# A change to a kernel

A Trainium2 kernel in raw Bass. Each change is traced through the code before it is run; then its result is given, and at the end why.

## The inputs

The reference program's inputs, by name, type and shape:

~~~text
r_dense: float32 [2048, 13]
r_sparse_idx: int32 [2048, 26]
L0_rec_emb_tables: float32 [26, 12500, 64]
L0_rec_dw1: float32 [13, 64]
L0_rec_db1: float32 [64]
L0_rec_dw2: float32 [64, 64]
L0_rec_db2: float32 [64]
L0_rec_ow1: float32 [2079, 512]
L0_rec_ob1: float32 [512]
L0_rec_ow2: float32 [512, 256]
L0_rec_ob2: float32 [256]
L0_rec_ow3: float32 [256, 128]
L0_rec_ob3: float32 [128]
L0_rec_ow4: float32 [128, 1]
L0_rec_ob4: float32 [1]
~~~

## The kernel

This version passes the check below.

~~~python
from contextlib import ExitStack
import numpy as np
import concourse.bass as bass
from concourse import mybir
F32 = mybir.dt.float32
I32 = mybir.dt.int32
U32 = mybir.dt.uint32
ALU = mybir.AluOpType
ACT = mybir.ActivationFunctionType
P = 128
GROUPS = [(0, 4), (4, 8), (8, 12), (12, 13)]
HALVES = [(0, 8), (8, 13)]
BATCH = 4
def kernel_body(
    nc: bass.Bass,
    dense_t: bass.AP,
    idx: bass.AP,
    first: bass.AP,
    table: bass.AP,
    dw1: bass.AP,
    dw2: bass.AP,
    ow1: bass.AP,
    ow1_pairs: bass.AP,
    ow2: bass.AP,
    ow3: bass.AP,
    ow4: bass.AP,
    biases: bass.AP,
    ident: bass.AP,
    out: bass.AP,
    V: int,
):
    ND, B = dense_t.shape
    D = dw1.shape[1]
    H1, H2, H3 = ow1.shape[1], ow2.shape[1], ow3.shape[1]
    TILES = B // P
    NF = idx.shape[2]
    NP = NF // 2
    SLOTS = NF + 1
    NDELTA = (SLOTS - 1) // 2
    NPAIR = SLOTS * NDELTA
    QUAD = 32
    PC = 3
    PR = ow1_pairs.shape[0] // PC
    M1, M2 = H1 // P, H2 // P
    CHUNK = 512
    RING = 4
    NG = len(GROUPS)
    N = BATCH * P
    BATCHES = TILES // BATCH
    SETS = P // QUAD
    HALF = QUAD // 2
    GCOLS = SETS * SLOTS
    assert PR * PC >= NPAIR + 1 and PR <= P and 2 * D == P and H3 == P and H1 == CHUNK and GROUPS[-1][1] == NP
    with ExitStack() as ctx:
        def sb(name, shape, dt=F32):
            return ctx.enter_context(nc.sbuf_tensor(name, shape, dt))
        def psum(name, shape):
            return ctx.enter_context(nc.psum_tensor(name, shape, F32))
        def sem(name):
            return ctx.enter_context(nc.semaphore(name))
        tr_ps = psum("tr_ps", [P, 2, CHUNK])
        gram_ps = psum("gram_ps", [P, SETS, CHUNK])
        l1_ps = psum("l1_ps", [P, CHUNK])
        top_ps = psum("top_ps", [P, CHUNK])
        first_sb = sb("first_sb", [P, 2, NF], I32)
        idx_raw = sb("idx_raw", [P, TILES, NF], I32)
        wrap = sb("wrap", [P, TILES, NF])
        idx_f = sb("idx_f", [P, TILES, NF])
        rows = sb("rows", [P, TILES, NF], U32)
        emb = sb("emb", [P, RING, NP, 2 * D])
        feat = [sb(f"feat{i}", [P, NP, P]) for i in range(3)]
        slots = [sb(f"slots{i}", [D, QUAD, SETS, QUAD]) for i in range(2)]
        gram_c = sb("gram_c", [P, QUAD, SLOTS])
        gram_b = sb("gram_b", [P, SLOTS + NDELTA, QUAD])
        pairs_b = sb("pairs_b", [P, PC * PR])
        pairs = sb("pairs", [PR, PC, P])
        dense_sb = sb("dense_sb", [ND, B])
        dense_h = sb("dense_h", [D, B])
        dense_e = sb("dense_e", [D, B])
        dw1_sb = sb("dw1_sb", [ND, D])
        dw2_sb = sb("dw2_sb", [D, D])
        w1_sb = sb("w1_sb", [P, NP, H1])
        w1d_sb = sb("w1d_sb", [D, H1])
        w1p_sb = sb("w1p_sb", [PR, PC, H1])
        w2_sb = sb("w2_sb", [P, M1, H2])
        w3_sb = sb("w3_sb", [P, M2, H3])
        w4_sb = sb("w4_sb", [P, 1])
        bias_sb = sb("bias_sb", [P, 6])
        ident_sb = sb("ident_sb", [P, P])
        h1 = sb("h1", [P, H1])
        h1t = [sb(f"h1t{i}", [P, M1, N]) for i in range(2)]
        h2 = sb("h2", [P, M2, N])
        h3 = sb("h3", [P, N])
        y = sb("y", [1, B])
        OB2, OB3, DB1, DB2, OB4 = 0, M2, M2 + 1, M2 + 2, M2 + 3
        first_in = sem("first_in")
        idx_in = sem("idx_in")
        dense_w_in = sem("dense_w_in")
        ident_in = sem("ident_in")
        w1_in = [sem(f"w1_in{n}") for n in range(NG)]
        w1x_in = sem("w1x_in")
        w234_in = sem("w234_in")
        gathered = [[sem(f"gathered{r}_{n}") for n in range(NG)] for r in range(RING)]
        out_stored = sem("out_stored")
        idx_step = sem("idx_step")
        rows_in = sem("rows_in")
        consts_in = sem("consts_in")
        dense1_done = sem("dense1_done")
        dense2_done = sem("dense2_done")
        dense_h_ready = sem("dense_h_ready")
        dense_e_ready = sem("dense_e_ready")
        transposed = sem("transposed")
        feat_act = sem("feat_act")
        feat_dve = sem("feat_dve")
        dense_slot = sem("dense_slot")
        slots_act = sem("slots_act")
        slots_dve = sem("slots_dve")
        gram_done = sem("gram_done")
        gram_act = sem("gram_act")
        gram_dve = sem("gram_dve")
        gram_turned = sem("gram_turned")
        gram_ext = sem("gram_ext")
        pairs_picked = sem("pairs_picked")
        pairs_turned = sem("pairs_turned")
        pairs_in = sem("pairs_in")
        l1_done = sem("l1_done")
        h1_ready = sem("h1_ready")
        h1_turned = sem("h1_turned")
        h1t_ready = sem("h1t_ready")
        l2_done = sem("l2_done")
        h2_act = sem("h2_act")
        h2_dve = sem("h2_dve")
        l3_done = sem("l3_done")
        h3_ready = sem("h3_ready")
        l4_done = sem("l4_done")
        y_ready = sem("y_ready")
        w1_dram = ow1[D:D + NP * P, :].rearrange("(k p) n -> p k n", p=P)
        block = ctx.enter_context(nc.Block())
        LAST = TILES + BATCH + 3
        def stage(t):
            b, s = divmod(t - BATCH - 2, BATCH)
            return (b, s) if 0 <= b < BATCHES else (None, None)
        @block.sync
        def _(sp):
            sp.dma_start(first_sb[:], first).then_inc(first_in, 16)
            sp.dma_start(ident_sb[:], ident).then_inc(ident_in, 16)
            for n, (a, b) in enumerate(GROUPS):
                sp.dma_start(w1_sb[:, a:b, :], w1_dram[:, a:b, :]).then_inc(w1_in[n], 16)
            sp.dma_start(w1d_sb[:], ow1[0:D, :]).then_inc(w1x_in, 16)
            sp.dma_start(w1p_sb[:], ow1_pairs.rearrange("(c r) n -> r c n", r=PR)).then_inc(w1x_in, 16)
            sp.dma_start(w2_sb[:], ow2.rearrange("(k p) n -> p k n", p=P)).then_inc(w234_in, 16)
            sp.dma_start(w3_sb[:], ow3.rearrange("(k p) n -> p k n", p=P)).then_inc(w234_in, 16)
            sp.dma_start(w4_sb[:], ow4).then_inc(w234_in, 16)
            sp.wait_ge(y_ready, BATCHES)
            sp.dma_start(out.rearrange("b o -> o b"), y[:]).then_inc(out_stored, 16)
            sp.wait_ge(out_stored, 16)
        @block.gpsimd
        def _(pool):
            for t in range(TILES):
                pool.wait_ge(rows_in, min(t, 1) + 1)
                if t >= 1:
                    pool.wait_ge(transposed, (t - 1) * NG + 2)
                for n, (a, b) in enumerate(GROUPS):
                    for c in range(2 * a, 2 * b):
                        pool.indirect_dma_start(
                            out=emb[:, t % RING, c // 2, c % 2 * D:(c % 2 + 1) * D], out_offset=None, in_=table,
                            in_offset=bass.IndirectOffsetOnAxis(ap=rows[:, t, c:c + 1], axis=0),
                        ).then_inc(gathered[t % RING][n], 16)
        @block.vector
        def _(dve):
            step = 0
            for a, b in ((0, 1), (1, TILES)):
                if a == 0:
                    dve.wait_ge(first_in, 16)
                    r = first_sb[:, 1:2, :]
                else:
                    dve.wait_ge(idx_in, 16)
                    r = idx_raw[:, a:b, :]
                w, f = wrap[:, a:b, :], idx_f[:, a:b, :]
                base = first_sb[:, 0:1, :].to_broadcast([P, b - a, NF])
                nc.vector.tensor_scalar(w, r, 0.0, float(V), ALU.is_lt, ALU.mult).then_inc(idx_step, 1)
                dve.wait_ge(idx_step, step + 1)
                nc.vector.scalar_tensor_tensor(out=f, in0=r, scalar=float(-V), in1=w,
                                               op0=ALU.max, op1=ALU.add).then_inc(idx_step, 1)
                dve.wait_ge(idx_step, step + 2)
                nc.vector.scalar_tensor_tensor(out=rows[:, a:b, :], in0=f, scalar=float(V - 1), in1=base,
                                               op0=ALU.min, op1=ALU.add).then_inc(rows_in, 1)
                step += 2
            for i in range(2):
                nc.vector.memset(slots[i][:, :, :, SLOTS:QUAD], 0.0).then_inc(consts_in, 1)
            nc.vector.memset(pairs_b[:, NPAIR:NPAIR + 1], 1.0).then_inc(consts_in, 1)
            nc.vector.memset(pairs_b[:, NPAIR + 1:PC * PR], 0.0).then_inc(consts_in, 1)
            dve.wait_ge(dense_w_in, 4 * 16)
            def evac_features(t, n):
                a, b = GROUPS[n]
                src = tr_ps[:, n % 2, 0:(b - a) * P].rearrange("p (k c) -> p k c", c=P)
                dve.wait_ge(transposed, t * NG + n + 1)
                nc.vector.tensor_copy(feat[t % 3][:, a:b, :], src).then_inc(feat_dve, 1)
            def odd_slots(t, h):
                a, b = HALVES[h]
                src = feat[t % 3][D:P, a:b, :].rearrange("p k (c i) -> p i c k", i=QUAD)
                dve.wait_ge(feat_act, 2 * t + h + 1)
                dve.wait_ge(feat_dve, 2 * t + h + 1)
                nc.vector.tensor_copy(slots[t % 2][:, :, :, NP + a:NP + b], src).then_inc(slots_dve, 1)
            def pairs_copy(t):
                dve.wait_ge(pairs_turned, t + 1)
                nc.vector.tensor_copy(pairs[:], tr_ps[0:PR, 0, 0:PC * P].rearrange(
                    "p (c b) -> p c b", b=P)).then_inc(pairs_in, 1)
            def hidden1_turn(t):
                dve.wait_ge(h1_turned, t + 1)
                c = t % BATCH * P
                nc.vector.tensor_copy(h1t[t // BATCH % 2][:, :, c:c + P],
                                      top_ps[:].rearrange("p (m b) -> p m b", b=P)).then_inc(h1t_ready, 1)
            def gram_copies(t, half):
                dve.wait_ge(gram_done, 2 * t + half + 1)
                for q in (2, 3):
                    src = gram_ps[q * QUAD:(q + 1) * QUAD, :, q * SLOTS:q * SLOTS + (SETS - 1) * GCOLS + SLOTS]
                    src = bass.AP(tensor=src.tensor, offset=src.offset,
                                  ap=[src.ap[0], [CHUNK, SETS], [GCOLS, SETS], [1, SLOTS]])
                    last = nc.vector.tensor_copy(
                        gram_c[q * QUAD:(q + 1) * QUAD, half * HALF:(half + 1) * HALF, :].rearrange(
                            "p (k r) g -> p k r g", r=SETS), src)
                last.then_inc(gram_dve, 1)
            def turn_gram(t):
                dve.wait_ge(gram_act, 2 * t + 2)
                dve.wait_ge(gram_dve, 2 * t + 2)
                nc.vector.transpose(gram_b[:, 0:SLOTS, :],
                                    gram_c[:].rearrange("p i g -> p g i")).then_inc(gram_turned, 1)
            def hidden2(b):
                dve.wait_ge(l2_done, b * M2 + 2)
                nc.vector.tensor_scalar(h2[:, 1, :], top_ps[:], bias_sb[:, OB2 + 1:OB2 + 2], 0.0,
                                        ALU.add, ALU.max).then_inc(h2_dve, 1)
            for t in range(LAST):
                if stage(t - 1)[1] == 1:
                    hidden2(stage(t - 1)[0])
                if 2 <= t < TILES + 2:
                    gram_copies(t - 2, 1)
                if t < TILES:
                    evac_features(t, 1)
                if 2 <= t < TILES + 2:
                    turn_gram(t - 2)
                if t < TILES:
                    evac_features(t, 3)
                if 3 <= t < TILES + 3:
                    hidden1_turn(t - 3)
                if 2 <= t < TILES + 2:
                    pairs_copy(t - 2)
                if 1 <= t < TILES + 1:
                    gram_copies(t - 1, 0)
                if t < TILES:
                    odd_slots(t, 0)
                    odd_slots(t, 1)
        @block.scalar
        def _(act):
            act.dma_start(idx_raw[:], idx).then_inc(idx_in, 16)
            act.dma_start(bias_sb[:], biases).then_inc(dense_w_in, 16)
            act.dma_start(dense_sb[:], dense_t).then_inc(dense_w_in, 16)
            act.dma_start(dw1_sb[:], dw1).then_inc(dense_w_in, 16)
            act.dma_start(dw2_sb[:], dw2).then_inc(dense_w_in, 16)
            act.wait_ge(dense_w_in, 4 * 16)
            for c in range(B // CHUNK):
                cols = slice(c * CHUNK, (c + 1) * CHUNK)
                act.wait_ge(dense1_done, c + 1)
                nc.scalar.activation(dense_h[:, cols], gram_ps[0:D, c, :], ACT.Relu,
                                     bias=bias_sb[0:D, DB1:DB1 + 1]).then_inc(dense_h_ready, 1)
            for c in range(B // CHUNK):
                cols = slice(c * CHUNK, (c + 1) * CHUNK)
                act.wait_ge(dense2_done, c + 1)
                nc.scalar.activation(dense_e[:, cols], gram_ps[0:D, c, :], ACT.Relu,
                                     bias=bias_sb[0:D, DB2:DB2 + 1]).then_inc(dense_e_ready, 1)
            act.wait_ge(dense_e_ready, B // CHUNK)
            def evac_features(t, n):
                a, b = GROUPS[n]
                src = tr_ps[:, n % 2, 0:(b - a) * P].rearrange("p (k c) -> p k c", c=P)
                act.wait_ge(transposed, t * NG + n + 1)
                nc.scalar.copy(feat[t % 3][:, a:b, :], src).then_inc(feat_act, 1)
            def even_slots(t, h):
                a, b = HALVES[h]
                src = feat[t % 3][0:D, a:b, :].rearrange("p k (c i) -> p i c k", i=QUAD)
                act.wait_ge(feat_act, 2 * t + h + 1)
                act.wait_ge(feat_dve, 2 * t + h + 1)
                nc.scalar.copy(slots[t % 2][:, :, :, a:b], src).then_inc(slots_act, 1)
            def gram_copies(t, half):
                act.wait_ge(gram_done, 2 * t + half + 1)
                for q in (0, 1):
                    src = gram_ps[q * QUAD:(q + 1) * QUAD, :, q * SLOTS:q * SLOTS + (SETS - 1) * GCOLS + SLOTS]
                    src = bass.AP(tensor=src.tensor, offset=src.offset,
                                  ap=[src.ap[0], [CHUNK, SETS], [GCOLS, SETS], [1, SLOTS]])
                    last = nc.scalar.copy(
                        gram_c[q * QUAD:(q + 1) * QUAD, half * HALF:(half + 1) * HALF, :].rearrange(
                            "p (k r) g -> p k r g", r=SETS), src)
                last.then_inc(gram_act, 1)
            def pick_pairs(t):
                act.wait_ge(gram_turned, t + 1)
                nc.scalar.copy(gram_b[:, SLOTS:SLOTS + NDELTA, SLOTS - NDELTA:SLOTS],
                               gram_b[:, 0:NDELTA, SLOTS - NDELTA:SLOTS]).then_inc(gram_ext, 1)
                act.wait_ge(gram_ext, t + 1)
                flat = gram_b[:].rearrange("p g f -> p (g f)")
                src = bass.AP(tensor=flat.tensor, offset=flat.offset + QUAD,
                              ap=[flat.ap[0], [QUAD + 1, SLOTS], [QUAD, NDELTA]])
                nc.scalar.copy(pairs_b[:, 0:NPAIR].rearrange("p (s d) -> p s d", d=NDELTA), src).then_inc(
                    pairs_picked, 1)
            def hidden1(t):
                act.wait_ge(l1_done, t + 1)
                nc.scalar.activation(h1[:], l1_ps[:], ACT.Relu).then_inc(h1_ready, 1)
            def hidden2(b):
                act.wait_ge(l2_done, b * M2 + 1)
                nc.scalar.activation(h2[:, 0, :], top_ps[:], ACT.Relu,
                                     bias=bias_sb[:, OB2:OB2 + 1]).then_inc(h2_act, 1)
            def hidden3(b):
                act.wait_ge(l3_done, b + 1)
                nc.scalar.activation(h3[:], top_ps[:], ACT.Relu,
                                     bias=bias_sb[:, OB3:OB3 + 1]).then_inc(h3_ready, 1)
            def result(b):
                act.wait_ge(l4_done, b + 1)
                nc.scalar.activation(y[0:1, b * N:(b + 1) * N], top_ps[0:1, :], ACT.Identity,
                                     bias=bias_sb[0:1, OB4:OB4 + 1]).then_inc(y_ready, 1)
            def dense_slots(t):
                nc.scalar.copy(slots[t % 2][:, :, :, NF], dense_e[:, t * P:(t + 1) * P].rearrange(
                    "p (c i) -> p i c", i=QUAD)).then_inc(dense_slot, 1)
            for t in range(LAST):
                if 3 <= t < TILES + 3:
                    hidden1(t - 3)
                b, s = stage(t - 1)
                if s == 0:
                    hidden2(b)
                elif s == 2:
                    hidden3(b)
                elif s == 3:
                    result(b)
                if 2 <= t < TILES + 2:
                    gram_copies(t - 2, 1)
                if t < TILES:
                    evac_features(t, 0)
                    evac_features(t, 2)
                if 2 <= t < TILES + 2:
                    pick_pairs(t - 2)
                if 1 <= t < TILES + 1:
                    gram_copies(t - 1, 0)
                if t < TILES:
                    dense_slots(t)
                    even_slots(t, 0)
                    even_slots(t, 1)
        @block.tensor
        def _(pe):
            pe.wait_ge(dense_w_in, 4 * 16)
            for c in range(B // CHUNK):
                nc.tensor.matmul(gram_ps[0:D, c, :], dw1_sb[:], dense_sb[:, c * CHUNK:(c + 1) * CHUNK],
                                 start=True, stop=True).then_inc(dense1_done, 1)
            for c in range(B // CHUNK):
                pe.wait_ge(dense_h_ready, c + 1)
                nc.tensor.matmul(gram_ps[0:D, c, :], dw2_sb[:], dense_h[:, c * CHUNK:(c + 1) * CHUNK],
                                 start=True, stop=True).then_inc(dense2_done, 1)
            pe.wait_ge(ident_in, 16)
            pe.wait_ge(consts_in, 4)
            pe.wait_ge(dense_e_ready, B // CHUNK)
            def transposes(t, n):
                a, b = GROUPS[n]
                if n == 0:
                    if t >= 3:
                        pe.wait_ge(pairs_in, t - 2)
                    elif t >= 1:
                        pe.wait_ge(feat_act, 2 * t)
                elif 2 * t + n // 2 > 0:
                    pe.wait_ge((feat_act, feat_dve)[n % 2], 2 * t + n // 2)
                pe.wait_ge(gathered[t % RING][n], (t // RING + 1) * 32 * (b - a))
                for k in range(a, b):
                    last = nc.tensor.transpose(tr_ps[:, n % 2, (k - a) * P:(k - a + 1) * P], emb[:, t % RING, k, :],
                                               ident_sb[:])
                last.then_inc(transposed, 1)
            def turn_pairs(t):
                pe.wait_ge(feat_act, 2 * min(t + 3, TILES))
                if t >= 1:
                    pe.wait_ge(pairs_in, t)
                pe.wait_ge(pairs_picked, t + 1)
                for c in range(PC):
                    mm = nc.tensor.transpose(tr_ps[0:PR, 0, c * P:(c + 1) * P],
                                             pairs_b[:, c * PR:(c + 1) * PR], ident_sb[:])
                mm.then_inc(pairs_turned, 1)
            def gram(t, half):
                if half == 0:
                    pe.wait_ge(dense_slot, t + 1)
                    pe.wait_ge(slots_act, 2 * t + 2)
                    pe.wait_ge(slots_dve, 2 * t + 2)
                if 2 * t + half > 0:
                    pe.wait_ge(gram_act, 2 * t + half)
                    pe.wait_ge(gram_dve, 2 * t + half)
                for i in range(half * HALF, (half + 1) * HALF):
                    k, r = i % HALF // SETS, i % SETS
                    mm = nc.tensor.matmul(gram_ps[:, k, r * GCOLS:(r + 1) * GCOLS], slots[t % 2][:, i].rearrange("p c f -> p (c f)"),
                                          slots[t % 2][:, i, :, 0:SLOTS],
                                          start=True, stop=True)
                mm.then_inc(gram_done, 1)
            def layer1_begins(t):
                if t >= 1:
                    pe.wait_ge(h1_ready, t)
                if t == 0:
                    pe.wait_ge(w1x_in, 32)
                    for s in w1_in:
                        pe.wait_ge(s, 16)
                pe.wait_ge(feat_act, 2 * t + 2)
                pe.wait_ge(feat_dve, 2 * t + 2)
                nc.tensor.matmul(l1_ps[:], dense_e[:, t * P:(t + 1) * P], w1d_sb[:], start=True, stop=False)
            def layer1(t, ks):
                for k in ks:
                    nc.tensor.matmul(l1_ps[:], feat[t % 3][:, k, :], w1_sb[:, k, :], start=False, stop=False)
            def layer1_pairs(t):
                pe.wait_ge(pairs_in, t + 1)
                for c in range(PC):
                    mm = nc.tensor.matmul(l1_ps[:], pairs[:, c, :], w1p_sb[:, c, :], start=False, stop=c == PC - 1)
                mm.then_inc(l1_done, 1)
            def turn_hidden1(t):
                pe.wait_ge(h1_ready, t + 1)
                if t >= 1:
                    pe.wait_ge(h1t_ready, t)
                b, s = stage(t + 2)
                if s is not None:
                    pe.wait_ge((h2_act, h2_dve, h3_ready, y_ready)[s], b + 1)
                for m in range(M1):
                    mm = nc.tensor.transpose(top_ps[:, m * P:(m + 1) * P], h1[:, m * P:(m + 1) * P], ident_sb[:])
                mm.then_inc(h1_turned, 1)
            def upper(t):
                b, s = stage(t)
                if t == BATCH + 2:
                    pe.wait_ge(w234_in, 48)
                pe.wait_ge(h1t_ready, min(t - 2, TILES))
                if s in (0, 1):
                    if s == 1:
                        pe.wait_ge(h2_act, b + 1)
                    for k in range(M1):
                        mm = nc.tensor.matmul(top_ps[:], w2_sb[:, k, s * P:(s + 1) * P], h1t[b % 2][:, k, :],
                                              start=(k == 0), stop=(k == M1 - 1))
                    mm.then_inc(l2_done, 1)
                elif s == 2:
                    pe.wait_ge(h2_act, b + 1)
                    pe.wait_ge(h2_dve, b + 1)
                    for k in range(M2):
                        mm = nc.tensor.matmul(top_ps[:], w3_sb[:, k, :], h2[:, k, :],
                                              start=(k == 0), stop=(k == M2 - 1))
                    mm.then_inc(l3_done, 1)
                else:
                    pe.wait_ge(h3_ready, b + 1)
                    nc.tensor.matmul(top_ps[0:1, :], w4_sb[:], h3[:], start=True, stop=True).then_inc(l4_done, 1)
            for t in range(LAST):
                if t < TILES:
                    transposes(t, 0)
                    transposes(t, 1)
                if 3 <= t < TILES + 3:
                    turn_hidden1(t - 3)
                if t < TILES:
                    transposes(t, 2)
                    transposes(t, 3)
                if 1 <= t < TILES + 1:
                    gram(t - 1, 0)
                if 2 <= t < TILES + 2:
                    turn_pairs(t - 2)
                    layer1_begins(t - 2)
                    layer1(t - 2, range(0, 4))
                if 1 <= t < TILES + 1:
                    gram(t - 1, 1)
                if 2 <= t < TILES + 2:
                    layer1(t - 2, range(4, NP))
                    layer1_pairs(t - 2)
                if stage(t)[0] is not None:
                    upper(t)
def pair_rows(slots, deltas, emb_of_slot):
    n = len(emb_of_slot)
    number = {}
    for f in range(n):
        for g in range(f + 1, n):
            number[f, g] = len(number)
    order = []
    for s in range(slots):
        for d in range(1, deltas + 1):
            f, g = emb_of_slot[s], emb_of_slot[(s + d) % slots]
            order.append(number[min(f, g), max(f, g)])
    return order
def kernel(**inputs):
    import numpy as _np
    import concourse.bacc as _bacc
    from concourse import mybir as _mybir
    from concourse.bass_utils import run_bass_kernel_spmd as _run
    x = {k.removeprefix("L0_rec_"): _np.asarray(v) for k, v in inputs.items()}
    NF, V, D = x["emb_tables"].shape
    B = x["r_dense"].shape[0]
    NP, SLOTS = NF // 2, NF + 1
    tiles = B // P
    idx = x["r_sparse_idx"].reshape(tiles, P, NF).transpose(1, 0, 2)
    emb_of_slot = [2 * k + 1 for k in range(NP)] + [2 * k + 2 for k in range(NP)] + [0]
    ow1_pairs = _np.zeros((3 * 118, x["ow1"].shape[1]), _np.float32)
    ow1_pairs[0:351] = x["ow1"][SLOTS * D:][_np.array(pair_rows(SLOTS, NF // 2, emb_of_slot))]
    ow1_pairs[351] = x["ob1"]
    biases = _np.zeros((P, 6), _np.float32)
    biases[:, 0:2] = x["ob2"].reshape(2, P).T
    biases[:, 2] = x["ob3"]
    biases[0:D, 3] = x["db1"]
    biases[0:D, 4] = x["db2"]
    biases[0, 5] = x["ob4"][0]
    base = _np.tile(_np.arange(NF, dtype=_np.int32) * V, (P, 1))
    arrays = {
        "dense_t_dram": x["r_dense"].T,
        "idx_dram": idx,
        "first_dram": _np.stack([base, idx[:, 0]], axis=1),
        "table_dram": x["emb_tables"].reshape(NF * V, D),
        "dw1_dram": x["dw1"],
        "dw2_dram": x["dw2"],
        "ow1_dram": x["ow1"],
        "ow1_pairs_dram": ow1_pairs,
        "ow2_dram": x["ow2"],
        "ow3_dram": x["ow3"],
        "ow4_dram": x["ow4"],
        "biases_dram": biases,
        "ident_dram": _np.eye(P, dtype=_np.float32),
    }
    arrays = {k: _np.ascontiguousarray(v) for k, v in arrays.items()}
    nc = _bacc.Bacc("TRN2", target_bir_lowering=False, num_devices=1)
    args = [nc.dram_tensor(k, a.shape, _mybir.dt.from_np(a.dtype), kind="ExternalInput").ap()
            for k, a in arrays.items()]
    args.append(nc.dram_tensor("out_dram", (B, 1), F32, kind="ExternalOutput").ap())
    kernel_body(nc, *args, V)
    r = _run(nc, [arrays], core_ids=[0])
    return r.results[0]["out_dram"]
~~~

## The check

Each version is built for the chip and then run in the instruction-level simulator with its race detector on. The run must end, and the outputs must be finite and agree with the reference within bounds. A version can fail by a data race, a semaphore race, a deadlock, NaN or inf, wrong values, a read of memory that it has not written, or a refusal by the build. The simulator fills memory that was never written with NaN and refuses most reads of bytes that still belong to an earlier tile.

## Change 1, to the kernel above

~~~diff
--- before.py
+++ after.py
@@ -10,7 +10,7 @@
 P = 128
 GROUPS = [(0, 4), (4, 8), (8, 12), (12, 13)]
 HALVES = [(0, 8), (8, 13)]
-BATCH = 4
+BATCHES = [(0, 4), (4, 8), (8, 12), (12, 15), (15, 16)]
 def kernel_body(
     nc: bass.Bass,
     dense_t: bass.AP,
@@ -45,12 +45,12 @@
     CHUNK = 512
     RING = 4
     NG = len(GROUPS)
-    N = BATCH * P
-    BATCHES = TILES // BATCH
+    N = max(b - a for a, b in BATCHES) * P
     SETS = P // QUAD
     HALF = QUAD // 2
     GCOLS = SETS * SLOTS
     assert PR * PC >= NPAIR + 1 and PR <= P and 2 * D == P and H3 == P and H1 == CHUNK and GROUPS[-1][1] == NP
+    assert TILES == BATCHES[-1][1] == 16
     with ExitStack() as ctx:
         def sb(name, shape, dt=F32):
             return ctx.enter_context(nc.sbuf_tensor(name, shape, dt))
@@ -60,20 +60,19 @@
             return ctx.enter_context(nc.semaphore(name))
         tr_ps = psum("tr_ps", [P, 2, CHUNK])
         gram_ps = psum("gram_ps", [P, SETS, CHUNK])
-        l1_ps = psum("l1_ps", [P, CHUNK])
-        top_ps = psum("top_ps", [P, CHUNK])
+        l1_ps = [psum(f"l1_ps{i}", [P, CHUNK]) for i in range(2)]
         first_sb = sb("first_sb", [P, 2, NF], I32)
         idx_raw = sb("idx_raw", [P, TILES, NF], I32)
         wrap = sb("wrap", [P, TILES, NF])
         idx_f = sb("idx_f", [P, TILES, NF])
         rows = sb("rows", [P, TILES, NF], U32)
         emb = sb("emb", [P, RING, NP, 2 * D])
-        feat = [sb(f"feat{i}", [P, NP, P]) for i in range(3)]
+        feat = [sb(f"feat{i}", [P, NP, P]) for i in range(2)]
         slots = [sb(f"slots{i}", [D, QUAD, SETS, QUAD]) for i in range(2)]
         gram_c = sb("gram_c", [P, QUAD, SLOTS])
-        gram_b = sb("gram_b", [P, SLOTS + NDELTA, QUAD])
-        pairs_b = sb("pairs_b", [P, PC * PR])
-        pairs = sb("pairs", [PR, PC, P])
+        gram_b = [sb(f"gram_b{i}", [P, SLOTS + NDELTA, QUAD]) for i in range(2)]
+        pairs_b = [sb(f"pairs_b{i}", [P, PC * PR]) for i in range(2)]
+        pairs = [sb(f"pairs{i}", [PR, PC, P]) for i in range(2)]
         dense_sb = sb("dense_sb", [ND, B])
         dense_h = sb("dense_h", [D, B])
         dense_e = sb("dense_e", [D, B])
@@ -87,7 +86,7 @@
         w4_sb = sb("w4_sb", [P, 1])
         bias_sb = sb("bias_sb", [P, 6])
         ident_sb = sb("ident_sb", [P, P])
-        h1 = sb("h1", [P, H1])
+        h1 = [sb(f"h1_{i}", [P, H1]) for i in range(2)]
         h1t = [sb(f"h1t{i}", [P, M1, N]) for i in range(2)]
         h2 = sb("h2", [P, M2, N])
         h3 = sb("h3", [P, N])
@@ -128,18 +127,23 @@
         h1_turned = sem("h1_turned")
         h1t_ready = sem("h1t_ready")
         l2_done = sem("l2_done")
-        h2_act = sem("h2_act")
-        h2_dve = sem("h2_dve")
         l3_done = sem("l3_done")
-        h3_ready = sem("h3_ready")
         l4_done = sem("l4_done")
-        y_ready = sem("y_ready")
+        upper_out = sem("upper_out")
         w1_dram = ow1[D:D + NP * P, :].rearrange("(k p) n -> p k n", p=P)
         block = ctx.enter_context(nc.Block())
-        LAST = TILES + BATCH + 3
+        LOOP = TILES - 1
         def stage(t):
-            b, s = divmod(t - BATCH - 2, BATCH)
-            return (b, s) if 0 <= b < BATCHES else (None, None)
+            b, s = divmod(t - 6, 4)
+            return (b, s) if b >= 0 else (None, None)
+        def upper_cols(b):
+            return (BATCHES[b][1] - BATCHES[b][0]) * P
+        def features_of(t):
+            if t == 12:
+                return [(11, 0, 14), (12, 0, 5)]
+            if t == 13:
+                return [(12, 5, 14), (13, 0, 10)]
+            return [(t - 1, 0, 14)] if t >= 1 else []
         @block.sync
         def _(sp):
             sp.dma_start(first_sb[:], first).then_inc(first_in, 16)
@@ -151,9 +155,10 @@
             sp.dma_start(w2_sb[:], ow2.rearrange("(k p) n -> p k n", p=P)).then_inc(w234_in, 16)
             sp.dma_start(w3_sb[:], ow3.rearrange("(k p) n -> p k n", p=P)).then_inc(w234_in, 16)
             sp.dma_start(w4_sb[:], ow4).then_inc(w234_in, 16)
-            sp.wait_ge(y_ready, BATCHES)
-            sp.dma_start(out.rearrange("b o -> o b"), y[:]).then_inc(out_stored, 16)
-            sp.wait_ge(out_stored, 16)
+            for b, (a, e) in enumerate(BATCHES):
+                sp.wait_ge(upper_out, 4 * b + 4)
+                sp.dma_start(out[a * P:e * P, :].rearrange("b o -> o b"), y[:, a * P:e * P]).then_inc(out_stored, 16)
+            sp.wait_ge(out_stored, 16 * len(BATCHES))
         @block.gpsimd
         def _(pool):
             for t in range(TILES):
@@ -188,29 +193,30 @@
                 step += 2
             for i in range(2):
                 nc.vector.memset(slots[i][:, :, :, SLOTS:QUAD], 0.0).then_inc(consts_in, 1)
-            nc.vector.memset(pairs_b[:, NPAIR:NPAIR + 1], 1.0).then_inc(consts_in, 1)
-            nc.vector.memset(pairs_b[:, NPAIR + 1:PC * PR], 0.0).then_inc(consts_in, 1)
+                nc.vector.memset(pairs_b[i][:, NPAIR:NPAIR + 1], 1.0).then_inc(consts_in, 1)
+                nc.vector.memset(pairs_b[i][:, NPAIR + 1:PC * PR], 0.0).then_inc(consts_in, 1)
             dve.wait_ge(dense_w_in, 4 * 16)
             def evac_features(t, n):
                 a, b = GROUPS[n]
                 src = tr_ps[:, n % 2, 0:(b - a) * P].rearrange("p (k c) -> p k c", c=P)
                 dve.wait_ge(transposed, t * NG + n + 1)
-                nc.vector.tensor_copy(feat[t % 3][:, a:b, :], src).then_inc(feat_dve, 1)
+                nc.vector.tensor_copy(feat[t % 2][:, a:b, :], src).then_inc(feat_dve, 1)
             def odd_slots(t, h):
                 a, b = HALVES[h]
-                src = feat[t % 3][D:P, a:b, :].rearrange("p k (c i) -> p i c k", i=QUAD)
+                src = feat[t % 2][D:P, a:b, :].rearrange("p k (c i) -> p i c k", i=QUAD)
                 dve.wait_ge(feat_act, 2 * t + h + 1)
                 dve.wait_ge(feat_dve, 2 * t + h + 1)
                 nc.vector.tensor_copy(slots[t % 2][:, :, :, NP + a:NP + b], src).then_inc(slots_dve, 1)
             def pairs_copy(t):
                 dve.wait_ge(pairs_turned, t + 1)
-                nc.vector.tensor_copy(pairs[:], tr_ps[0:PR, 0, 0:PC * P].rearrange(
+                nc.vector.tensor_copy(pairs[t % 2][:], tr_ps[0:PR, 0, 0:PC * P].rearrange(
                     "p (c b) -> p c b", b=P)).then_inc(pairs_in, 1)
             def hidden1_turn(t):
                 dve.wait_ge(h1_turned, t + 1)
-                c = t % BATCH * P
-                nc.vector.tensor_copy(h1t[t // BATCH % 2][:, :, c:c + P],
-                                      top_ps[:].rearrange("p (m b) -> p m b", b=P)).then_inc(h1t_ready, 1)
+                b = sum(t >= e for _, e in BATCHES)
+                c = (t - BATCHES[b][0]) * P
+                nc.vector.tensor_copy(h1t[b % 2][:, :, c:c + P],
+                                      l1_ps[t % 2][:].rearrange("p (m b) -> p m b", b=P)).then_inc(h1t_ready, 1)
             def gram_copies(t, half):
                 dve.wait_ge(gram_done, 2 * t + half + 1)
                 for q in (2, 3):
@@ -224,32 +230,56 @@
             def turn_gram(t):
                 dve.wait_ge(gram_act, 2 * t + 2)
                 dve.wait_ge(gram_dve, 2 * t + 2)
-                nc.vector.transpose(gram_b[:, 0:SLOTS, :],
+                if t >= 2:
+                    dve.wait_ge(pairs_picked, t - 1)
+                nc.vector.transpose(gram_b[t % 2][:, 0:SLOTS, :],
                                     gram_c[:].rearrange("p i g -> p g i")).then_inc(gram_turned, 1)
             def hidden2(b):
-                dve.wait_ge(l2_done, b * M2 + 2)
-                nc.vector.tensor_scalar(h2[:, 1, :], top_ps[:], bias_sb[:, OB2 + 1:OB2 + 2], 0.0,
-                                        ALU.add, ALU.max).then_inc(h2_dve, 1)
-            for t in range(LAST):
+                n = upper_cols(b)
+                dve.wait_ge(l2_done, 2 * b + 2)
+                nc.vector.tensor_scalar(h2[:, 1, 0:n], tr_ps[:, 1, 0:n], bias_sb[:, OB2 + 1:OB2 + 2], 0.0,
+                                        ALU.add, ALU.max).then_inc(upper_out, 1)
+            for t in range(LOOP):
                 if stage(t - 1)[1] == 1:
                     hidden2(stage(t - 1)[0])
-                if 2 <= t < TILES + 2:
+                if t >= 2:
                     gram_copies(t - 2, 1)
-                if t < TILES:
-                    evac_features(t, 1)
-                if 2 <= t < TILES + 2:
+                evac_features(t, 1)
+                if t >= 2:
                     turn_gram(t - 2)
-                if t < TILES:
-                    evac_features(t, 3)
-                if 3 <= t < TILES + 3:
+                if 3 <= t <= 12:
                     hidden1_turn(t - 3)
-                if 2 <= t < TILES + 2:
+                evac_features(t, 3)
+                if t >= 2:
                     pairs_copy(t - 2)
-                if 1 <= t < TILES + 1:
+                if t >= 1:
                     gram_copies(t - 1, 0)
-                if t < TILES:
-                    odd_slots(t, 0)
-                    odd_slots(t, 1)
+                odd_slots(t, 0)
+                odd_slots(t, 1)
+                if t in (12, 13):
+                    hidden1_turn(t - 2)
+            gram_copies(13, 1)
+            turn_gram(13)
+            hidden1_turn(12)
+            gram_copies(14, 0)
+            gram_copies(14, 1)
+            turn_gram(14)
+            evac_features(15, 1)
+            pairs_copy(13)
+            pairs_copy(14)
+            hidden1_turn(13)
+            evac_features(15, 3)
+            odd_slots(15, 0)
+            odd_slots(15, 1)
+            hidden1_turn(14)
+            hidden2(2)
+            gram_copies(15, 0)
+            gram_copies(15, 1)
+            turn_gram(15)
+            hidden2(3)
+            pairs_copy(15)
+            hidden1_turn(15)
+            hidden2(4)
         @block.scalar
         def _(act):
             act.dma_start(idx_raw[:], idx).then_inc(idx_in, 16)
@@ -273,10 +303,10 @@
                 a, b = GROUPS[n]
                 src = tr_ps[:, n % 2, 0:(b - a) * P].rearrange("p (k c) -> p k c", c=P)
                 act.wait_ge(transposed, t * NG + n + 1)
-                nc.scalar.copy(feat[t % 3][:, a:b, :], src).then_inc(feat_act, 1)
+                nc.scalar.copy(feat[t % 2][:, a:b, :], src).then_inc(feat_act, 1)
             def even_slots(t, h):
                 a, b = HALVES[h]
-                src = feat[t % 3][0:D, a:b, :].rearrange("p k (c i) -> p i c k", i=QUAD)
+                src = feat[t % 2][0:D, a:b, :].rearrange("p k (c i) -> p i c k", i=QUAD)
                 act.wait_ge(feat_act, 2 * t + h + 1)
                 act.wait_ge(feat_dve, 2 * t + h + 1)
                 nc.scalar.copy(slots[t % 2][:, :, :, a:b], src).then_inc(slots_act, 1)
@@ -292,35 +322,37 @@
                 last.then_inc(gram_act, 1)
             def pick_pairs(t):
                 act.wait_ge(gram_turned, t + 1)
-                nc.scalar.copy(gram_b[:, SLOTS:SLOTS + NDELTA, SLOTS - NDELTA:SLOTS],
-                               gram_b[:, 0:NDELTA, SLOTS - NDELTA:SLOTS]).then_inc(gram_ext, 1)
+                g = gram_b[t % 2]
+                nc.scalar.copy(g[:, SLOTS:SLOTS + NDELTA, SLOTS - NDELTA:SLOTS],
+                               g[:, 0:NDELTA, SLOTS - NDELTA:SLOTS]).then_inc(gram_ext, 1)
                 act.wait_ge(gram_ext, t + 1)
-                flat = gram_b[:].rearrange("p g f -> p (g f)")
+                flat = g[:].rearrange("p g f -> p (g f)")
                 src = bass.AP(tensor=flat.tensor, offset=flat.offset + QUAD,
                               ap=[flat.ap[0], [QUAD + 1, SLOTS], [QUAD, NDELTA]])
-                nc.scalar.copy(pairs_b[:, 0:NPAIR].rearrange("p (s d) -> p s d", d=NDELTA), src).then_inc(
+                nc.scalar.copy(pairs_b[t % 2][:, 0:NPAIR].rearrange("p (s d) -> p s d", d=NDELTA), src).then_inc(
                     pairs_picked, 1)
             def hidden1(t):
                 act.wait_ge(l1_done, t + 1)
-                nc.scalar.activation(h1[:], l1_ps[:], ACT.Relu).then_inc(h1_ready, 1)
+                nc.scalar.activation(h1[t % 2][:], l1_ps[t % 2][:], ACT.Relu).then_inc(h1_ready, 1)
             def hidden2(b):
-                act.wait_ge(l2_done, b * M2 + 1)
-                nc.scalar.activation(h2[:, 0, :], top_ps[:], ACT.Relu,
-                                     bias=bias_sb[:, OB2:OB2 + 1]).then_inc(h2_act, 1)
+                n = upper_cols(b)
+                act.wait_ge(l2_done, 2 * b + 1)
+                nc.scalar.activation(h2[:, 0, 0:n], tr_ps[:, 1, 0:n], ACT.Relu,
+                                     bias=bias_sb[:, OB2:OB2 + 1]).then_inc(upper_out, 1)
             def hidden3(b):
+                n = upper_cols(b)
                 act.wait_ge(l3_done, b + 1)
-                nc.scalar.activation(h3[:], top_ps[:], ACT.Relu,
-                                     bias=bias_sb[:, OB3:OB3 + 1]).then_inc(h3_ready, 1)
+                nc.scalar.activation(h3[:, 0:n], tr_ps[:, 1, 0:n], ACT.Relu,
+                                     bias=bias_sb[:, OB3:OB3 + 1]).then_inc(upper_out, 1)
             def result(b):
+                n, c = upper_cols(b), BATCHES[b][0] * P
                 act.wait_ge(l4_done, b + 1)
-                nc.scalar.activation(y[0:1, b * N:(b + 1) * N], top_ps[0:1, :], ACT.Identity,
-                                     bias=bias_sb[0:1, OB4:OB4 + 1]).then_inc(y_ready, 1)
+                nc.scalar.activation(y[0:1, c:c + n], tr_ps[0:1, 1, 0:n], ACT.Identity,
+                                     bias=bias_sb[0:1, OB4:OB4 + 1]).then_inc(upper_out, 1)
             def dense_slots(t):
                 nc.scalar.copy(slots[t % 2][:, :, :, NF], dense_e[:, t * P:(t + 1) * P].rearrange(
                     "p (c i) -> p i c", i=QUAD)).then_inc(dense_slot, 1)
-            for t in range(LAST):
-                if 3 <= t < TILES + 3:
-                    hidden1(t - 3)
+            for t in range(LOOP):
                 b, s = stage(t - 1)
                 if s == 0:
                     hidden2(b)
@@ -328,19 +360,44 @@
                     hidden3(b)
                 elif s == 3:
                     result(b)
-                if 2 <= t < TILES + 2:
+                if t >= 2:
                     gram_copies(t - 2, 1)
-                if t < TILES:
-                    evac_features(t, 0)
-                    evac_features(t, 2)
-                if 2 <= t < TILES + 2:
+                evac_features(t, 0)
+                evac_features(t, 2)
+                if t >= 2:
                     pick_pairs(t - 2)
-                if 1 <= t < TILES + 1:
+                if t >= 1:
                     gram_copies(t - 1, 0)
-                if t < TILES:
-                    dense_slots(t)
-                    even_slots(t, 0)
-                    even_slots(t, 1)
+                dense_slots(t)
+                even_slots(t, 0)
+                even_slots(t, 1)
+                if t >= 2:
+                    hidden1(t - 2)
+            gram_copies(13, 1)
+            pick_pairs(13)
+            gram_copies(14, 0)
+            gram_copies(14, 1)
+            pick_pairs(14)
+            hidden2(2)
+            evac_features(15, 0)
+            hidden1(13)
+            hidden1(14)
+            evac_features(15, 2)
+            dense_slots(15)
+            even_slots(15, 0)
+            even_slots(15, 1)
+            gram_copies(15, 0)
+            hidden3(2)
+            result(2)
+            gram_copies(15, 1)
+            hidden2(3)
+            pick_pairs(15)
+            hidden1(15)
+            hidden3(3)
+            result(3)
+            hidden2(4)
+            hidden3(4)
+            result(4)
         @block.tensor
         def _(pe):
             pe.wait_ge(dense_w_in, 4 * 16)
@@ -352,30 +409,29 @@
                 nc.tensor.matmul(gram_ps[0:D, c, :], dw2_sb[:], dense_h[:, c * CHUNK:(c + 1) * CHUNK],
                                  start=True, stop=True).then_inc(dense2_done, 1)
             pe.wait_ge(ident_in, 16)
-            pe.wait_ge(consts_in, 4)
+            pe.wait_ge(consts_in, 6)
             pe.wait_ge(dense_e_ready, B // CHUNK)
             def transposes(t, n):
                 a, b = GROUPS[n]
-                if n == 0:
-                    if t >= 3:
-                        pe.wait_ge(pairs_in, t - 2)
-                    elif t >= 1:
-                        pe.wait_ge(feat_act, 2 * t)
-                elif 2 * t + n // 2 > 0:
+                if 2 * t + n // 2 > 0:
                     pe.wait_ge((feat_act, feat_dve)[n % 2], 2 * t + n // 2)
+                if n == 0 and t >= 3:
+                    pe.wait_ge(pairs_in, min(t - 2, 13))
+                if n == 1 and stage(t - 1)[0] is not None:
+                    pe.wait_ge(upper_out, 4 * stage(t - 1)[0] + stage(t - 1)[1] + 1)
                 pe.wait_ge(gathered[t % RING][n], (t // RING + 1) * 32 * (b - a))
                 for k in range(a, b):
                     last = nc.tensor.transpose(tr_ps[:, n % 2, (k - a) * P:(k - a + 1) * P], emb[:, t % RING, k, :],
                                                ident_sb[:])
                 last.then_inc(transposed, 1)
-            def turn_pairs(t):
-                pe.wait_ge(feat_act, 2 * min(t + 3, TILES))
+            def turn_pairs(t, evacuated):
+                pe.wait_ge(feat_act, evacuated)
                 if t >= 1:
                     pe.wait_ge(pairs_in, t)
                 pe.wait_ge(pairs_picked, t + 1)
                 for c in range(PC):
                     mm = nc.tensor.transpose(tr_ps[0:PR, 0, c * P:(c + 1) * P],
-                                             pairs_b[:, c * PR:(c + 1) * PR], ident_sb[:])
+                                             pairs_b[t % 2][:, c * PR:(c + 1) * PR], ident_sb[:])
                 mm.then_inc(pairs_turned, 1)
             def gram(t, half):
                 if half == 0:
@@ -391,78 +447,120 @@
                                           slots[t % 2][:, i, :, 0:SLOTS],
                                           start=True, stop=True)
                 mm.then_inc(gram_done, 1)
-            def layer1_begins(t):
-                if t >= 1:
-                    pe.wait_ge(h1_ready, t)
-                if t == 0:
-                    pe.wait_ge(w1x_in, 32)
-                    for s in w1_in:
-                        pe.wait_ge(s, 16)
-                pe.wait_ge(feat_act, 2 * t + 2)
-                pe.wait_ge(feat_dve, 2 * t + 2)
-                nc.tensor.matmul(l1_ps[:], dense_e[:, t * P:(t + 1) * P], w1d_sb[:], start=True, stop=False)
-            def layer1(t, ks):
-                for k in ks:
-                    nc.tensor.matmul(l1_ps[:], feat[t % 3][:, k, :], w1_sb[:, k, :], start=False, stop=False)
-            def layer1_pairs(t):
+            def features1(t, a, b):
+                for n in range(a, b):
+                    if n == 0:
+                        if t == 0:
+                            pe.wait_ge(w1x_in, 32)
+                            for w in w1_in:
+                                pe.wait_ge(w, 16)
+                        if t >= 2:
+                            pe.wait_ge(h1t_ready, t - 1)
+                        nc.tensor.matmul(l1_ps[t % 2][:], dense_e[:, t * P:(t + 1) * P], w1d_sb[:],
+                                         start=True, stop=False)
+                    else:
+                        if n in (1, 9):
+                            pe.wait_ge(feat_act, 2 * t + 1 + n // 9)
+                            pe.wait_ge(feat_dve, 2 * t + 1 + n // 9)
+                        nc.tensor.matmul(l1_ps[t % 2][:], feat[t % 2][:, n - 1, :], w1_sb[:, n - 1, :],
+                                         start=False, stop=False)
+            def pairs1(t):
                 pe.wait_ge(pairs_in, t + 1)
                 for c in range(PC):
-                    mm = nc.tensor.matmul(l1_ps[:], pairs[:, c, :], w1p_sb[:, c, :], start=False, stop=c == PC - 1)
+                    mm = nc.tensor.matmul(l1_ps[t % 2][:], pairs[t % 2][:, c, :], w1p_sb[:, c, :],
+                                          start=False, stop=c == PC - 1)
                 mm.then_inc(l1_done, 1)
             def turn_hidden1(t):
                 pe.wait_ge(h1_ready, t + 1)
-                if t >= 1:
-                    pe.wait_ge(h1t_ready, t)
-                b, s = stage(t + 2)
-                if s is not None:
-                    pe.wait_ge((h2_act, h2_dve, h3_ready, y_ready)[s], b + 1)
                 for m in range(M1):
-                    mm = nc.tensor.transpose(top_ps[:, m * P:(m + 1) * P], h1[:, m * P:(m + 1) * P], ident_sb[:])
+                    mm = nc.tensor.transpose(l1_ps[t % 2][:, m * P:(m + 1) * P], h1[t % 2][:, m * P:(m + 1) * P],
+                                             ident_sb[:])
                 mm.then_inc(h1_turned, 1)
-            def upper(t):
-                b, s = stage(t)
-                if t == BATCH + 2:
-                    pe.wait_ge(w234_in, 48)
-                pe.wait_ge(h1t_ready, min(t - 2, TILES))
+            def upper(b, s, newest):
+                n = upper_cols(b)
+                pe.wait_ge(feat_dve, 2 * newest + 2)
+                if b + s > 0:
+                    pe.wait_ge(upper_out, 4 * b + s)
+                if s == 0:
+                    pe.wait_ge(h1t_ready, BATCHES[b][1])
+                    if b == 0:
+                        pe.wait_ge(w234_in, 48)
                 if s in (0, 1):
-                    if s == 1:
-                        pe.wait_ge(h2_act, b + 1)
                     for k in range(M1):
-                        mm = nc.tensor.matmul(top_ps[:], w2_sb[:, k, s * P:(s + 1) * P], h1t[b % 2][:, k, :],
+                        mm = nc.tensor.matmul(tr_ps[:, 1, 0:n], w2_sb[:, k, s * P:(s + 1) * P], h1t[b % 2][:, k, 0:n],
                                               start=(k == 0), stop=(k == M1 - 1))
                     mm.then_inc(l2_done, 1)
                 elif s == 2:
-                    pe.wait_ge(h2_act, b + 1)
-                    pe.wait_ge(h2_dve, b + 1)
                     for k in range(M2):
-                        mm = nc.tensor.matmul(top_ps[:], w3_sb[:, k, :], h2[:, k, :],
+                        mm = nc.tensor.matmul(tr_ps[:, 1, 0:n], w3_sb[:, k, :], h2[:, k, 0:n],
                                               start=(k == 0), stop=(k == M2 - 1))
                     mm.then_inc(l3_done, 1)
                 else:
-                    pe.wait_ge(h3_ready, b + 1)
-                    nc.tensor.matmul(top_ps[0:1, :], w4_sb[:], h3[:], start=True, stop=True).then_inc(l4_done, 1)
-            for t in range(LAST):
-                if t < TILES:
-                    transposes(t, 0)
-                    transposes(t, 1)
-                if 3 <= t < TILES + 3:
+                    nc.tensor.matmul(tr_ps[0:1, 1, 0:n], w4_sb[:], h3[:, 0:n], start=True, stop=True).then_inc(l4_done, 1)
+            for t in range(LOOP - 1):
+                transposes(t, 0)
+                transposes(t, 1)
+                if 3 <= t <= 12:
                     turn_hidden1(t - 3)
-                if t < TILES:
-                    transposes(t, 2)
-                    transposes(t, 3)
-                if 1 <= t < TILES + 1:
+                transposes(t, 2)
+                transposes(t, 3)
+                if t >= 1:
                     gram(t - 1, 0)
-                if 2 <= t < TILES + 2:
-                    turn_pairs(t - 2)
-                    layer1_begins(t - 2)
-                    layer1(t - 2, range(0, 4))
-                if 1 <= t < TILES + 1:
-                    gram(t - 1, 1)
-                if 2 <= t < TILES + 2:
-                    layer1(t - 2, range(4, NP))
-                    layer1_pairs(t - 2)
+                if t >= 2:
+                    turn_pairs(t - 2, 2 * t + 2)
+                    pairs1(t - 2)
+                for n, (u, a, b) in enumerate(features_of(t)):
+                    if n == 0:
+                        features1(u, a, a + 5)
+                        gram(t - 1, 1)
+                        features1(u, a + 5, b)
+                    else:
+                        turn_hidden1(t - 2)
+                        features1(u, a, b)
                 if stage(t)[0] is not None:
-                    upper(t)
+                    upper(*stage(t), t)
+            transposes(14, 0)
+            transposes(14, 1)
+            transposes(14, 2)
+            transposes(14, 3)
+            gram(13, 0)
+            turn_pairs(12, 30)
+            pairs1(12)
+            features1(13, 10, 14)
+            gram(13, 1)
+            turn_hidden1(12)
+            features1(14, 0, 7)
+            gram(14, 0)
+            features1(14, 7, 14)
+            gram(14, 1)
+            upper(2, 0, 14)
+            transposes(15, 0)
+            transposes(15, 1)
+            turn_pairs(13, 31)
+            pairs1(13)
+            turn_pairs(14, 31)
+            pairs1(14)
+            turn_hidden1(13)
+            features1(15, 0, 9)
+            pe.wait_ge(pairs_in, 15)
+            transposes(15, 2)
+            transposes(15, 3)
+            features1(15, 9, 14)
+            turn_hidden1(14)
+            upper(2, 1, 15)
+            gram(15, 0)
+            upper(2, 2, 15)
+            upper(2, 3, 15)
+            gram(15, 1)
+            upper(3, 0, 15)
+            upper(3, 1, 15)
+            turn_pairs(15, 32)
+            pairs1(15)
+            upper(3, 2, 15)
+            turn_hidden1(15)
+            upper(3, 3, 15)
+            for s in range(4):
+                upper(4, s, 15)
 def pair_rows(slots, deltas, emb_of_slot):
     n = len(emb_of_slot)
     number = {}
~~~

### Trace

1. The hunks, in order.
- `BATCHES` becomes five tile ranges; `N` stays 512.
- `top_ps` goes; `l1_ps` becomes two banks. PSUM total: 2 + 4 + 2 = 8 banks.
- `feat` drops to two buffers; `gram_b`, `pairs_b`, `pairs`, `h1` are doubled.
- `h2_act`, `h2_dve`, `h3_ready`, `y_ready` merge into `upper_out`.
- `LOOP = 15`, new `stage`, `upper_cols`, `features_of`.
- Sync: five stores on `out_stored`.
- DVE: six memsets, `t % 2` buffers, a `pairs_picked` wait in `turn_gram`, upper layers read `tr_ps[:, 1]`, a written-out tail.
- ACT: the same renames, `hidden1(t - 2)` at the loop's end, a tail.
- PE: new waits in `transposes`, `features1`, `pairs1`, `turn_hidden1` into `l1_ps`, `upper` into `tr_ps[:, 1]`, a tail.

2. SBUF: `feat` loses 6656 B per partition; the doubled buffers add 5120 + 1416 + 1536 + 2048 = 10120 B. Net growth is 3464 B, small. `consts_in` receives 3 × 2 = 6 increments, matching `wait_ge(consts_in, 6)`.

3. `upper_out` has two producers. Can a wait be met by the wrong one? Stage (b, s) raises it to 4b+s+1, and `upper(b, s)` waits `upper_out >= 4 * b + s` before its matmul, so each increment follows all earlier ones. The chain is serial. Final count 20 meets sync's `4 * 4 + 4`. Only the final value 80 of `out_stored` is awaited.

4. Bank `tr_ps[:, 1]`. `upper(*stage(t), t)` waits `feat_dve >= 2t+2`, the evacuation of group 3. `transposes(t, 1)` waits `upper_out >= 4b+s+1` for `stage(t-1)`: t=7 waits 1, t=14 waits 8 (`result(1)`), t=15 has stage(14) = (2,0) and waits 9, raised by ACT's `hidden2(2)` after `upper(2, 0, 14)`, which PE issues earlier. From `upper(2, 1, 15)` on, `feat_dve >= 32` holds. The bank has one user at a time.

5. Bank `tr_ps[:, 0]` in the tail. `turn_pairs(12, 30)` follows `evac_features(14, 2)` (feat_act 30). `transposes(15, 0)` waits `pairs_in >= 13`, the `pairs_copy(12)`. `turn_pairs(13, 31)` waits `evac_features(15, 0)`; `turn_pairs(14, 31)` waits `pairs_in >= 14`; `pe.wait_ge(pairs_in, 15)` precedes `transposes(15, 2)`; `turn_pairs(15, 32)` follows `evac_features(15, 2)`. Each reuse is guarded.

6. `l1_ps[t % 2]`. `features1(t, 0, ·)` waits `h1t_ready >= t-1`, the DVE copy of tile t-2 out of that bank. In trip t ≤ 12 PE runs `turn_hidden1(t-3)` before `features1(t-1)`. Trip 12 turns tiles 9 and 10, trip 13 turns 11, then `features1(13, 0, 10)` waits 12; DVE's `hidden1_turn(t - 2)` for t = 12, 13 supplies 11 and 12. Tiles 14 and 15 wait 13 and 14, from `hidden1_turn(12)` and `(13)`. Groups of two tiles sit in different banks, so one `start=True` does not clear the other's bits (the Trainium skill, PSUM — Partial Sum Buffer). `turn_hidden1(t)` waits `h1_ready >= t+1`, so ACT has left the bank.

7. `feat[t % 2]`: does the evacuation of tile t overwrite tile t-2 under a reader? For t ≤ 14 group 0, `features1(t-2)` completes in PE trip t-1, before `transposes(t, 0)`; matmuls complete in program order. Tile 12 finishes in trip 13; tile 13's last part `features1(13, 10, 14)` precedes `transposes(15, 0)`. Slot copies of t-2 are awaited by `gram(t-2, 0)` in trip t-1. `features1(15, 0, 9)` waits 31 on both counters (groups 0, 1), `n == 9` waits 32. In trip 12, `features1(12, 0, 5)` reads k = 0..3 after waits of 25; trip 13 reads k = 4..7 under those same waits. No stale read.

8. `slots[t % 2]`. `dense_slots(t)` carries no wait. In the loop it follows ACT's `gram_copies(t-2, 1)` wait on `gram_done`; `dense_slots(15)` follows the waits of `gram_copies(14, 1)`, beyond `gram(13, 1)`. DVE's `odd_slots` have the same predecessors.

9. `gram_c` is still a single buffer, written by ACT (partitions 0–63) and DVE (64–127), and read whole by DVE's `turn_gram(t)`. What orders ACT's `gram_copies(t+1, 0)` after `turn_gram(t)`? On ACT, `pick_pairs(t)` with `wait_ge(gram_turned, t + 1)` stands before it: loop trips, `pick_pairs(13)` before `gram_copies(14, 0)`, `pick_pairs(14)` before `gram_copies(15, 0)`. The ACT side is ordered.

10. The DVE side. In the loop `turn_gram(t-2)` is followed by `pairs_copy(t-2)`, which waits `pairs_turned`, chained through `pairs_picked` and `gram_turned`, and only then `gram_copies(t-1, 0)`. The tail reads `turn_gram(13)`, `hidden1_turn(12)`, `gram_copies(14, 0)`; `pairs_copy(13)` has moved later. The waits in between: `h1_turned >= 13` and `gram_done >= 29`. What has PE waited on before `gram(14, 0)`? `pairs_picked >= 13` (gram_turned 13, tile 12), `h1_ready >= 13` (ACT's `hidden1(12)`, before `pick_pairs(13)`), `h1t_ready >= 13`, `gram_act`/`gram_dve >= 28`, and the slot counters at 30.

11. `h1t_ready >= 13` decides it. `features1(14, 0, 7)` waits on it before `gram(14, 0)`, and it is raised on completion of `hidden1_turn(12)`, which DVE issues after `turn_gram(13)`. The DVE queue is strict FIFO; the hazard in the Trainium skill, VectorE: DVE Perf Modes, is read-after-write, while this is an overwrite after a read, with a semaphore round trip through PE behind a later DVE instruction. `gram_copies(14, 0)` is thus ordered after the transpose. For tile 15, `pairs_copy(14)` stands between `turn_gram(14)` and `gram_copies(15, 0)`.

12. `gram_b`, `pairs_b`, `pairs`, `h1`. `turn_gram(t)` waits `pairs_picked >= t-1`. `pick_pairs(14)` overwrites `pairs_b[0]`: gram_turned 15 follows `gram(14, 1)`, after `turn_pairs(12)` on PE. `pick_pairs(15)` follows `gram(15, 1)`, after `turn_pairs(13)`. `pairs_copy(t)` follows `turn_pairs(t)`, after `pairs1(t-2)`. `hidden1(14)` follows `pairs1(14)`, after `turn_hidden1(12)`; `hidden1(15)` follows `turn_hidden1(13)`.

13. `h1t[b % 2]`. `hidden1_turn(8)` (trip 11) follows `upper(0, 1)` (trip 7); tile 12 follows `upper(1, 1)` (trip 11); `turn_hidden1(15)` follows `upper(2, 1)`. Batch 3 reads 384 columns, batch 4 reads 128, all written; `upper` waits `h1t_ready` 4, 8, 12, 15, 16.

14. Deadlock in the tail. PE `gram(14, 0)` needs ACT's `gram_copies(13, 1)`, first in ACT's tail. `turn_pairs(13, 31)`: ACT runs `pick_pairs(14)`, `hidden2(2)`, `evac_features(15, 0)`, all fed by earlier PE work. `turn_pairs(14)`: DVE `evac_features(15, 1)`, `pairs_copy(13)`. `features1(15, 0)`: `pairs_copy(14)`, `hidden1_turn(13)`. `upper(2, 2)` needs DVE `hidden2(2)`, behind `hidden1_turn(14)`, available. `gram(15, 1)` needs both `gram_copies(15, 0)`, available. `upper(3, 0)` needs `result(2)`; `upper(3, 1)` needs ACT `hidden2(3)` behind `gram_copies(15, 1)`. `turn_pairs(15)` needs `turn_gram(15)`, before DVE's `hidden2(3)`. `turn_hidden1(15)` needs `hidden1(15)`, before `hidden3(3)`. The pool's wait for t=15 is 58, met by `transposes(14, 1)`. No cycle appears.

15. Counts, banks and queue orders all close. The riskiest new access is DVE's `gram_copies(14, 0)` overwriting `gram_c` after `turn_gram(13)`, closed by `pe.wait_ge(h1t_ready, t - 1)` in `features1(14, 0, 7)`. The version is expected to pass.

Verdict before the run: it passes the check (chance of passing: 77 in 100).

### Result

The version passed the check. It also gave the right result on a Trainium2 chip.

## Why change 1 passed

A near version failed with a data race:

~~~text
PsumBankConflict: PSUM bank conflict (core 0): PE WRITE(tr_ps) and the earlier Activation READ(tr_ps) both use PSUM bank 0, partitions 0-31, and nothing orders them: the earlier instruction is Activation instruction #199 and engine PE is only synchronized with Activation instructions through #198.
Prior Instruction I-2149 : ACT TensorCopy wait:S[transposed]>=61 out=[dt.float32@feat1_set:[[1664, 128], [1, 512]]] in=[dt.float32@tr_ps_set:[[1024, 128], [1, 512]]]  update:S[feat_act]++1
[cut]
~~~

From that version to this one:

~~~diff
--- before.py
+++ after.py
@@ -425,6 +425,6 @@
                                                ident_sb[:])
                 last.then_inc(transposed, 1)
-            def turn_pairs(t, newest):
-                pe.wait_ge(feat_act, 2 * newest + 2)
+            def turn_pairs(t, evacuated):
+                pe.wait_ge(feat_act, evacuated)
                 if t >= 1:
                     pe.wait_ge(pairs_in, t)
@@ -508,5 +508,5 @@
                     gram(t - 1, 0)
                 if t >= 2:
-                    turn_pairs(t - 2, t)
+                    turn_pairs(t - 2, 2 * t + 2)
                     pairs1(t - 2)
                 for n, (u, a, b) in enumerate(features_of(t)):
@@ -525,5 +525,5 @@
             transposes(14, 3)
             gram(13, 0)
-            turn_pairs(12, 14)
+            turn_pairs(12, 30)
             pairs1(12)
             features1(13, 10, 14)
@@ -537,10 +537,11 @@
             transposes(15, 0)
             transposes(15, 1)
-            turn_pairs(13, 14)
+            turn_pairs(13, 31)
             pairs1(13)
-            turn_pairs(14, 14)
+            turn_pairs(14, 31)
             pairs1(14)
             turn_hidden1(13)
             features1(15, 0, 9)
+            pe.wait_ge(pairs_in, 15)
             transposes(15, 2)
             transposes(15, 3)
@@ -554,5 +555,5 @@
             upper(3, 0, 15)
             upper(3, 1, 15)
-            turn_pairs(15, 15)
+            turn_pairs(15, 32)
             pairs1(15)
             upper(3, 2, 15)
~~~

The tightest place is PSUM bank 0, `tr_ps[:, 0]`, in the tail. There `transposes(15, 0)` refills the bank before `turn_pairs(13, ·)` and `turn_pairs(14, ·)` write it again. ACT's `evac_features(15, 0)` must read it out in between. That copy waits `transposed >= 15 * 4 + 0 + 1 = 61` and raises `feat_act` to 31. The message names this copy: I-2149, `wait:S[transposed]>=61`, output `feat1`.

The near version called `turn_pairs(13, 14)`, which waits `feat_act >= 2 * 14 + 2 = 30`, one copy short of the read, #199. The #198 in the message is the ACT instruction just before that read, `hidden2(2)`, which `transposes(15, 1)` awaits through `upper_out >= 9`. The message is cut before it names the PE write; in the code, the first PE write to bank 0 after `transposes(15, 0)` is the first transpose of `turn_pairs(13, 14)`. `turn_pairs(13, 31)` with `pe.wait_ge(feat_act, evacuated)` closes the gap.

The rule, from the Trainium skill, PSUM — Partial Sum Buffer: two engines on one bank × quadrant need a semaphore between them, or the chip raises `PSUM_COLLISION` when they access it at once. The original kernel was protected by `2 * min(t + 3, TILES)`, and there `turn_pairs` always followed all four transposes of its trip.

The added `pe.wait_ge(pairs_in, 15)` repeats before `transposes(15, 2)` the wait for DVE's `pairs_copy(14)`; the `pairs_in` wait in `transposes` covers only `n == 0`. Its removal alone is not run; `pairs1(14)` waits the same value earlier on PE.

The trace in hindsight. Step 5 decided it: it matched each tail `turn_pairs` wait to the ACT copy it must follow. 30 follows `evac_features(14, 2)`, 31 follows `evac_features(15, 0)`, and 32 follows `evac_features(15, 2)`. The near version failed on exactly the 31. Step 11's ordering of `gram_copies(14, 0)` after `turn_gram(13)` through `h1t_ready >= 13` drew no race report from the simulator, and the chip run gave right values.

To carry over. When a hand-written tail interleaves a new tile's transposes with an older tile's use of the same PSUM bank, recount each wait against the latest read of that bank in the new order. A formula from the steady loop can fall one increment short.
